# A change to a kernel

A Trainium2 kernel in raw Bass. Each change is traced through the code before it is run; then its result is given, and at the end why.

## The inputs

From the reference program:

~~~python
kernel_name = 'mk_gnn_preln_d4_gnn_r32_810ac8'
~~~

The reference program's inputs, by name, type and shape:

~~~text
x: float32 [3125, 64]
src: int32 [103125]
dst: int32 [103125]
edge_attr_64: float32 [103125, 64]
edge_attr_8: float32 [103125, 8]
edge_weight: float32 [103125]
L0_gnn_W: float32 [64, 64]
L0_gnn_a: float32 [1, 128]
L0_gnn_ln_gamma: float32 [64]
L0_gnn_ln_beta: float32 [64]
L1_gnn_Wk1: float32 [64, 64]
L1_gnn_Wk2: float32 [64, 64]
L1_gnn_Wk3: float32 [64, 576]
L1_gnn_Wv1: float32 [64, 64]
L1_gnn_Wv2: float32 [64, 64]
L1_gnn_Wv3: float32 [64, 576]
L1_gnn_W_logit: float32 [128, 4]
L1_gnn_W_out: float32 [576, 64]
L2_gnn_W: float32 [64, 64]
L2_gnn_a_src: float32 [64]
L2_gnn_a_dst: float32 [64]
L2_gnn_b: float32 [64]
L3_gnn_attn_w: float32 [128]
~~~

## The kernel

This version passes the check below. Parts that the changes do not touch are left out, as marked.

~~~python
from contextlib import ExitStack, contextmanager
import concourse.bass as bass
from concourse import mybir
P = 128
N, D, E = 3125, 64, 103125
NB = -(-N // P)
NP = NB * P
W = 808
K = 4
T = W // K
TW = K * P
S = 8
PAD_SRC, PAD_DST = NP, NP - 1
GE = 512
GN = P * W // GE
G1 = GN - P
KE = GE // P
WD = 20
WN = -(-N // WD)
BW = NB * WD
SL = 360
WIDE = 16
assert GN + WN - 1 <= SL and SL % 8 == 0
COLS = 512
NJ = -(-N // COLS)
CROW = 3126
CSIZE = NP * N
FAR = 1.0e9
BIG = 1.0e30
EPS = 1e-5
HEADS = ((0, 10), (10, 28), (28, 46), (46, 64))
ORDER = (0, 2, 1, 3)
HROWS = NP + P
C_ID, C_SEL, C_NID = 0, P, P + 4 * P
C_AFTER, C_WRAP = C_NID + NB, C_NID + NB + P
C_ALL = C_WRAP + P
C_GROUP = C_ALL + COLS
C_END = C_GROUP + 6
class Steps:
    def __init__(self, eng, sem):
        self.eng, self.sem, self.n, self.var = eng, sem, 0, None
    def ran(self, ins):
        ins.then_inc(self.sem, 1)
        self.n += 1
    def settle(self):
        if self.var is None:
            if self.n:
                self.eng.wait_ge(self.sem, self.n)
        else:
            self.eng.wait_ge(self.sem, self.var + self.n)
    def do(self, ins):
        self.ran(ins)
        self.settle()
    @contextmanager
    def loop(self, trips, steps):
        n = self.n
        with self.eng.Fori(0, trips) as i:
            self.var = i * steps
            yield i
            assert self.n - n == steps, (self.n - n, steps)
        self.var, self.n = None, n + trips * steps
def build(nc, x_in, src_in, dst_in, dst_before, dst_after, ea64, ea8, ew, w0, a0, gam, bet, wk1, wk2, wk3, wv1, wv2, wv3,
          wlog, wout, w2, a2s, a2d, b2, aw3, const, out):
    F32, BF16, F16, I32 = mybir.dt.float32, mybir.dt.bfloat16, mybir.dt.float16, mybir.dt.int32
    ALU, ACT, AX = mybir.AluOpType, mybir.ActivationFunctionType, mybir.AxisListType.X
    c_flat = nc.dram_tensor("c_flat", (CSIZE, 1), F32).ap()
    c_rows = c_flat.rearrange("(b p f) o -> b p (f o)", b=NB, p=P)
    c_cols = c_flat.rearrange("(b p f) o -> p b (f o)", b=NB, p=P)
    slots = nc.dram_tensor("slots", (P * SL, BW), F32).ap()
    slots_v = slots.rearrange("(p s) f -> p s f", p=P)
    mask_rows = nc.dram_tensor("mask_rows", (NB, P, N), BF16).ap()
    h_table = nc.dram_tensor("h_table", (HROWS, D), F32).ap()
    placed = nc.dram_tensor("placed", (P * W + NP, D), F32).ap()
    placed_v = placed[0:P * W, :].rearrange("(p c) f -> p (c f)", p=P)
    xs_dump = nc.dram_tensor("xs_dump", (P, W * D), F32).ap()
    sh_rows = nc.dram_tensor("sh_rows", (2, 3 * S, P * W), BF16).ap()
    hs_dump = nc.dram_tensor("hs_dump", (T, D, TW), F32).ap()
    run_rows = nc.dram_tensor("run_rows", (P * W, D), F32).ap()
    run_v = run_rows.rearrange("(p c) f -> p (c f)", p=P)
    with ExitStack() as ctx:
        def sb(name, shape, dt=F32):
            return ctx.enter_context(nc.sbuf_tensor(name, shape, dt))
        def sem(name):
            return ctx.enter_context(nc.semaphore(name))
# ... lines 85 to 93 left out
        srci = sb("srci", [P, W], I32)
        dsti = sb("dsti", [P, W], I32)
        same_prev = sb("same_prev", [P, W])
        same_next = sb("same_next", [P, W])
        exist = sb("exist", [P, NB])
        first_end = sb("first_end", [P, 1], I32)
# ... lines 100 to 114 left out
        ARENA = 34624
        arena = sb("arena", [P, ARENA])
        firstc = sb("firstc", [P, 2])
        lowest = sb("lowest", [P, 1])
        cnt, cnt_in, row_f = (sb(n, [P, NB])[:, :] for n in ("cnt", "cnt_in", "row_f"))
        class Carve:
            def __init__(self):
                self.at = 0
            def __call__(self, cols, dt=F32):
                words = cols if dt in (F32, I32) else -(-cols // 2)
                assert self.at + words <= ARENA, (self.at, words)
                v = arena[:, self.at:self.at + words]
                self.at += words
                return v if dt == F32 else v.bitcast(dt)
# ... lines 129 to 138 left out
        lowf, keyf = (cb(2 * GE).rearrange("p (h n) -> p h n", h=2) for _ in range(2))
        dprev = cb(W, I32)
        dnext = cb(W, I32)
        walkc = cb(C_END - C_ALL)
        iota, group_c = walkc[:, 0:COLS], walkc[:, COLS:COLS + 6]
# ... lines 144 to 165 left out
        cmp3 = big_m
        zeros = m_row[:, 0:CROW]
        found = [m_row[:, i * W:(i + 1) * W].bitcast(I32) for i in range(3)]
        junk_b = m_row[:, 3 * W:3 * W + W // 2].bitcast(BF16)
# ... lines 170 to 191 left out
        def stage():
            c = Carve()
            c.at = stage_at
            return c
# ... lines 196 to 239 left out
        banks = ctx.enter_context(nc.psum_tensor("banks", [P, 8 * COLS], F32))
# ... lines 241 to 243 left out
        dve_steps = sem("dve_steps")
        loaded, wloaded, consts = sem("loaded"), sem("wloaded"), sem("consts")
        setup_d, setup_p, setup_a = sem("setup_d"), sem("setup_p"), sem("setup_a")
        walk_in, key_ps, key_sb = sem("walk_in"), sem("key_ps"), sem("key_sb")
        hot_ready = sem("hot_ready")
# ... lines 249 to 253 left out
        relaid_out = [sem(f"relaid_out{i}") for i in range(2)]
        placed_zeroed, placed_out, seed_in = sem("placed_zeroed"), sem("placed_out"), sem("seed_in")
        counted, shifted = sem("counted"), sem("shifted")
        first_in = [sem(f"first_in{i}") for i in range(2)]
# ... lines 258 to 302 left out
        def barrier(eng, k):
            eng.drain().then_inc(phase, 1)
            eng.wait_ge(phase, 5 * k)
        def at(sem_, value, eng):
            if not (isinstance(value, int) and value <= 0):
                eng.wait_ge(sem_, value)
        def fence(eng, go):
            eng.sem_inc(go, 1)
        block = ctx.enter_context(nc.Block())
        def each(first, last, body):
            for b in range(first, last):
                body(b, b % 4, b // 4, b // 2)
        @block.sync
        def _(sp):
# ... lines 317 to 325 left out
            sp.dma_start(cst[:, :], const[:, 0:C_ALL]).then_inc(consts, 16)
            sp.dma_start(srci[:, :], src_in).then_inc(loaded, 16)
            sp.dma_start(dsti[:, :], dst_in).then_inc(loaded, 16)
            sp.dma_start(dprev, dst_before).then_inc(loaded, 16)
            sp.dma_start(dnext, dst_after).then_inc(loaded, 16)
            sp.wait_ge(setup_d, 1)
            sp.dma_start(x[:, 0:NB - 1, :], x_in[0:(NB - 1) * P, :].rearrange("(b p) f -> p b f", p=P)).then_inc(loaded, 16)
            sp.dma_start(x[0:N - (NB - 1) * P, NB - 1, :], x_in[(NB - 1) * P:N, :]).then_inc(loaded, 16)
            sp.dma_start(wtmp[:, 0, :], w0).then_inc(wloaded, 16)
            sp.dma_start(wtmp[:, 1, :], w2).then_inc(wloaded, 16)
            with nc.allow_non_contiguous_dma(reason="columns of 64 numbers"):
                for k in range(2):
                    sp.dma_start(vtmp[:, 0, k:k + 1], a0[0, k * D:(k + 1) * D].rearrange("(d o) -> d o", o=1)).then_inc(wloaded, 16)
                sp.dma_start(vtmp[:, 1, 0:1], a2s.rearrange("(d o) -> d o", o=1)).then_inc(wloaded, 16)
                sp.dma_start(vtmp[:, 1, 1:2], a2d.rearrange("(d o) -> d o", o=1)).then_inc(wloaded, 16)
                for k in range(2):
                    sp.dma_start(main[:, 2, D + k:D + k + 1], aw3[k * D:(k + 1) * D].rearrange("(d o) -> d o", o=1)).then_inc(wloaded, 16)
            for dest, row in ((gamb, gam), (betb, bet), (b2b, b2)):
                sp.dma_start(dest[:, :], row.rearrange("(o d) -> o d", o=1).to_broadcast([P, D])).then_inc(wloaded, 16)
            sp.wait_ge(setup_d, 2)
            sp.dma_start(h_table[NP:HROWS, :], zeros[:, 0:D]).then_inc(table_out, 16)
            def flush(q, par):
                sp.wait_ge(summed, q * 4 + 4)
                if not isinstance(q, int):
                    fence(sp, sp_go)
                sp.dma_start(slots_v[:, bass.ds(q * 4, 4), :], fbuf[par]).then_inc(flushed[par], 16)
            for i in range(SL // 8):
                for par in range(2):
                    flush(i * 2 + par, par)
            for i in range(-(-WN // WIDE)):
                n = min(WIDE * WD, N - i * WIDE * WD)
                for half, (lo, nb) in enumerate(((0, 13), (13, 12))):
                    sp.wait_ge(relaid_sb, 2 * i + half + 1)
                    sp.dma_start(c_cols[:, lo:lo + nb, i * WIDE * WD:i * WIDE * WD + n],
                                 relaid[half][:, 0:nb * WIDE * WD].rearrange("p (b f) -> p b f", b=nb)[:, :, 0:n]).then_inc(relaid_out[half], 16)
            for half in range(2):
                sp.wait_ge(relaid_out[half], 16 * -(-WN // WIDE))
            barrier(sp, 1)
            def load_pass(rows, tiles, arrived, used, base):
                n = len(tiles)
                def one(b, r, quarter=None, half=None):
                    if not (isinstance(b, int) and b < n):
                        sp.wait_ge(used, b + (base + 1 - n))
                        if not isinstance(b, int):
                            fence(sp, sp_go)
                    sp.dma_start(tiles[r % n], rows[bass.ds(b, 1), :, :].rearrange("o p f -> (o p) f")).then_inc(arrived[r % n], 16)
                for b in range(n):
                    one(b, b)
                each(n, NB, one)
            def load4(b, r):
                sp.dma_start(ctile4[r % 4], c_rows[bass.ds(b, 1), :, :].rearrange("o p f -> (o p) f")).then_inc(c4_in[r % 4], 16)
            def store_mask(b, r):
                sp.wait_ge(masked, b + 1)
                if not isinstance(b, int):
                    fence(sp, sp_go)
                sp.dma_start(mask_rows[bass.ds(b, 1), :, :].rearrange("o p f -> (o p) f"), mask[r % 2]).then_inc(mask_out[r % 2], 16)
            def turn4(b, r, quarter, half):
                store_mask(b, r)
                sp.wait_ge(p_ready, b - 1)
                if not isinstance(b, int):
                    fence(sp, sp_go)
                load4(b + 2, r + 2)
# ... lines 388 to 424 left out
            def p1_load(t, par):
                sp.dma_start(eat[par], ea64[bass.ds(t, 1), :, :].rearrange("o p f -> (o p) f")).then_inc(ea_in[par], 16)
            def p1_first(t, par):
                sp.dma_start(first[par], placed_v[:, bass.ds(t * (K * D), K * D)]).then_inc(first_in[par], 16)
            def p1_components(t, par):
                for k in range(2):
                    sp.dma_start(sht[par][D * k:D * k + 3 * S, :], sh_rows[0, :, bass.ds(t * TW, TW)]).then_inc(sht_in[par], 16)
            def p1_rows(t, par, n):
                sp.wait_ge(gathered[par], n)
                sp.dma_start(xs_dump[:, bass.ds(t * (K * D), K * D)], xs[par]).then_inc(xs_out[par], 16)
            def p1_value(t, par):
                sp.wait_ge(h2v_sb, t + 1)
                sp.dma_start(hs_dump[bass.ds(t, 1), :, :].rearrange("o d n -> (o d) n"), h2v[par][0:D, :]).then_inc(hs_out[par], 16)
            full = K * 16
            def p1_turn(t, par, n, more=2):
                p1_rows(t, par, n)
                if more > 1:
                    sp.wait_ge(u_ready, t + 1)
                    p1_first(t + 2, par)
                if more:
                    sp.wait_ge(h1_ps, t)
                    p1_load(t + 1, 1 - par)
                sp.wait_ge(tb_ps, t * 4 - 4)
                p1_components(t, par)
                p1_value(t - 1, 1 - par)
# ... lines 450 to 473 left out
            def p2_rows(t, par):
                sp.dma_start(xs2[par], xs_dump[:, bass.ds(t * (K * D), K * D)]).then_inc(tile_in[par], 16)
            def p2_hidden(t, par):
                for k in range(2):
                    sp.dma_start(hv[par][k * D:(k + 1) * D, :], hs_dump[bass.ds(t, 1), :, :].rearrange("o p f -> (o p) f")).then_inc(hidden_in[par], 16)
                    sp.dma_start(sht2[par][D * k:D * k + 3 * S, :], sh_rows[1, :, bass.ds(t * TW, TW)]).then_inc(hidden_in[par], 16)
            def p2_store(t, par):
                sp.wait_ge(run_sb, t + 1)
                sp.dma_start(run_v[:, bass.ds(t * (K * D), K * D)], run[par]).then_inc(run_out[par], 16)
            def p2_turn(t, par, store=True, rows=True):
                sp.wait_ge(y_ps, t * 5 - 5)
                p2_hidden(t, par)
                if store:
                    p2_store(t - 3, 1 - par)
                if rows:
                    sp.wait_ge(xa_sb, t)
                    p2_rows(t + 1, 1 - par)
# ... lines 491 to 517 left out
        def _(pool):
            for par in range(2):
                pool.wait_ge(flushed[par], 16 * (SL // 8))
            pool.wait_ge(placed_zeroed, 16 * -(-W * D // CROW))
            pool.wait_ge(table_out, 16)
            for i in range(-(-WN // WIDE)):
                if i >= 2:
                    pool.wait_ge(relaid_sb, 2 * i - 2)
                for w in range(i * WIDE, min(i * WIDE + WIDE, WN)):
                    pool.indirect_dma_start(out=win[i % 2][:, (w % WIDE) * BW:(w % WIDE + 1) * BW], out_offset=None, in_=slots,
                                            in_offset=bass.IndirectOffsetOnAxis(ap=slot_i[:, w:w + 1], axis=0)).then_inc(win_in[i % 2], 16)
                if i == 1:
                    pool.wait_ge(rows_ready, 1)
                for b in range(3 * i - 3, min(3 * i, NB)) if i else ():
                    if b >= 3:
                        pool.wait_ge(row_counted, b - 2)
# ... lines 534 to 542 left out
            pool.indirect_dma_start(out=seed[:, :], out_offset=None, in_=h_table,
                                    in_offset=bass.IndirectOffsetOnAxis(ap=dsti[:, 0:1], axis=0)).then_inc(seed_in, 16)
            for v in (wb, wl, k3[4], wo[4], wo[5], sht[0], sht[1]):
                z = pool.memset(v, 0.0)
            z.then_inc(setup_p, 1)
            def p1_gather(t, par, n):
                if n is not None:
                    pool.wait_ge(xs_out[par], n * 16)
                    pool.wait_ge(u_ready, t - 1)
                pool.wait_ge(idx_ready, t + 1)
                if not isinstance(t, int):
                    fence(pool, pool_go)
                for k in range(K):
                    pool.indirect_dma_start(out=xs[par][:, k * D:(k + 1) * D], out_offset=None, in_=h_table,
                                            in_offset=bass.IndirectOffsetOnAxis(ap=gidx[par][:, k:k + 1], axis=0)).then_inc(gathered[par], 16)
# ... lines 558 to 567 left out
            def p2_xa(t, par, n):
                pool.wait_ge(tile_in[par], n)
                if not (isinstance(t, int) and t < 2):
                    pool.wait_ge(xa_ps, t - 1)
                    fence(pool, pool_go)
                ac = logit[:, bass.ds(t * K, K), :]
                o = xa[par].rearrange("p (c f) -> p c f", c=K)
                i0 = xs2[par].rearrange("p (c f) -> p c f", c=K)
                for hd, (lo, hi) in enumerate(HEADS):
                    pool.tensor_tensor(o[:, :, lo:hi], i0[:, :, lo:hi], ac[:, :, hd:hd + 1].to_broadcast([P, K, hi - lo]), ALU.mult)
                pool.tensor_tensor(x0[par].rearrange("p (c f) -> p c f", c=K), i0, ac[:, :, 0:1].to_broadcast([P, K, D]), ALU.mult).then_inc(xa_sb, 1)
            p2_xa(0, 0, 16)
# ... lines 580 to 595 left out
        def _(pe):
            pe.wait_ge(setup_d, 3)
            def over_groups(dest, left, right):
                for h, n in enumerate((P, G1)):
                    last = pe.matmul(dest, left(h, n), right[h][0:n, :], start=h == 0, stop=h == 1)
                return last
            def select(bank, of, k):
                over_groups(ps[bank][:, 0:SL], lambda h, n: of[0:n, h, k * P:(k + 1) * P], chosen).then_inc(key_ps, 1)
# ... lines 604 to 614 left out
            def step(s, r):
                pe.wait_ge(hot_ready, s + 1)
                pe.wait_ge(left_ready, s + 1)
                at(summed, s - 1, pe)
                if not isinstance(s, int):
                    fence(pe, pe_go)
                for k in range(KE):
                    last = pe.matmul(ps[4 + r % 2][:, 0:BW], row_hot[r][:, k * P:(k + 1) * P], col_hot[r][:, k * BW:(k + 1) * BW],
                                     start=k == 0, stop=k == KE - 1)
                last.then_inc(counted_ps, 1)
# ... lines 625 to 630 left out
            pe.wait_ge(consts, 16)
            pe.wait_ge(setup_d, 4)
            pe.matmul(ps[0][:, 0:P], ones[:, :], diag0, start=True, stop=True).then_inc(setup_a, 1)
            pe.wait_ge(wloaded, 16 * 11)
            for k in range(2):
                last = pe.transpose(ps[1 + k][0:D, 0:D], wtmp[:, k, :], ident[0:D, 0:D])
            last.then_inc(setup_a, 1)
            pe.wait_ge(setup_d, 5)
            pe.matmul(ps[3][0:D, 0:2], wtmp[:, 0, :], vtmp[:, 0, :], start=True, stop=True)
            pe.matmul(ps[4][0:D, 0:2], wtmp[:, 2, :], vtmp[:, 1, :], start=True, stop=True).then_inc(setup_a, 1)
            pe.wait_ge(setup_d, 6)
            def node_stage(k, layer):
                pe.wait_ge(h_ready, layer + 1)
# ... lines 644 to 653 left out
                for j in range(NJ):
                    if j == 4:
                        pe.wait_ge(proj_sb, 4 * (k + 1))
                    n = min(COLS, NP - j * COLS)
                    pe.matmul(ps[(4 + j) % 8][:, 0:n], vrep[:, k, :], ht[:, j * COLS:j * COLS + n], start=True, stop=True).then_inc(brow_ps, 1)
            def sums(base, rows):
                def body(b, par, i):
                    pe.wait_ge(p_ready, b + (base + 1))
                    if not isinstance(b, int):
                        fence(pe, pe_go)
                    for j in range(NJ):
                        n = min(COLS, N - j * COLS)
                        last = pe.matmul(ps[j][0:rows, 0:n], lw[par][:, 0:rows], ptile[par][:, j * COLS:j * COLS + n],
                                         start=isinstance(b, int) and b == 0, stop=isinstance(b, int) and b == NB - 1)
                    last.then_inc(pv_done, 1)
# ... lines 669 to 674 left out
            def back(k, rows):
                pe.wait_ge(ot_sb, NJ * (k + 1))
                pe.wait_ge(ot_clear, k + 1)
                for b in range(NB):
                    last = pe.transpose(ps[b // 7][:, (b % 7) * rows:(b % 7 + 1) * rows], ot[0:rows, b * P:(b + 1) * P], ident[0:rows, 0:rows])
                    if b % 7 == 6 or b == NB - 1:
                        last.then_inc(agg_ps, 1)
# ... lines 682 to 692 left out
            def p1(t, par, front, heavy, late, n, m=None):
                q = 1 - par
                wait = lambda s_, v: at(s_, v, pe)
                def guard():
                    if not isinstance(t, int):
                        fence(pe, pe_go)
                def tb(j):
                    wait(bt_sb, (t - 1) * 4 + j - 1)
                    if j == 0:
                        pe.wait_ge(sht_in[q], m * 32)
                    guard()
                    rows = slice(D * (j % 2), D * (j % 2 + 1))
                    pe.matmul(ps[5 + j % 2][:, :], sel[rows, j, :], sht[q][rows, :], start=True, stop=True).then_inc(tb_ps, 1)
                def kmm(j):
                    wait(bt_sb, (t - 1) * 4 + j + 1)
                    guard()
                    for k in range(2):
                        last = pe.matmul(ps[7][k * D:(k + 1) * D, 0:TW // 2], k3[j], bt[j][:, k * (TW // 2):(k + 1) * (TW // 2)], start=j == 0, stop=j == 3)
                    if j == 3:
                        last.then_inc(yk_ps, 1)
# ... lines 713 to 722 left out
                if late:
                    wait(prod_sb, t - 1)
                    wait(lg_sb, t - 2)
                    wait(ut_sb, min(t, T) if isinstance(t, int) else t)
                    guard()
                    for g in range(2):
# ... lines 729 to 771 left out
            def flip(n, out_rows, src, cols):
                pe.wait_ge(chain_d, n)
                pe.transpose(out_rows, src, ident[0:cols, 0:cols]).then_inc(chain_p, 1)
            flip(1, ps[0][0:4, 0:P], repl[:, 0:4], P)
            flip(2, ps[1][0:4, 0:P], repl[:, 4:8], P)
            for k in range(4):
                flip(3 + 2 * k, ps[2][0:4, 0:P], tail4[:, :], P)
                lo = 0 if k % 2 == 0 else 1
                flip(4 + 2 * k, ps[3][:, 0:4], chainr[0:4, lo:lo + P], 4)
            barrier(pe, 5)
            def p2(t, par, front, heavy, late, n=None):
                q = 1 - par
                wait = lambda s_, v: at(s_, v, pe)
                def guard():
                    if not isinstance(t, int):
                        fence(pe, pe_go)
                def tb(j, tile, v):
                    rows = slice(D * (j % 2), D * (j % 2 + 1))
                    pe.matmul(ps[3 + j % 2][:, :], sel[rows, j, :], v[rows, :], start=True, stop=True).then_inc(tv_ps, 1)
                def y(j):
                    rows = slice(j % 2 * D, (j % 2 + 1) * D)
                    if j < 4:
                        last = pe.matmul(ps[5 + j % 2][:, :], v3[j][rows, :], hv[q][rows, :], start=True, stop=True)
                    else:
                        for half in range(2):
                            last = pe.matmul(ps[1][half * D:(half + 1) * D, 0:TW // 2], v3[4][rows, 0:D],
                                             hv[q][rows, half * (TW // 2):(half + 1) * (TW // 2)], start=True, stop=True)
                    last.then_inc(y_ps, 1)
                def om(j):
                    for k in range(2):
                        if j < 4:
                            last = pe.matmul(ps[2][k * D:(k + 1) * D, 0:TW // 2], wo[j], vt[j][:, k * (TW // 2):(k + 1) * (TW // 2)], start=j == 0, stop=False)
                        else:
                            last = pe.matmul(ps[2][k * D:(k + 1) * D, 0:TW // 2], wo[4 + k], vt[4], start=False, stop=True)
                    return last
# ... lines 807 to 870 left out
            for k, layer in enumerate((2, 3)):
# ... lines 872 to 878 left out
                for j in range(NJ):
                    n = min(COLS, NP - j * COLS)
                    pe.wait_ge(diag_sb, NJ * k + j + 1)
                    pe.matmul(ps[j][:, 0:n], ones[:, :], m_row[:, j * COLS:j * COLS + n], start=True, stop=True).then_inc(mrow_ps, 1)
                pe.wait_ge(mrow_sb, NJ * (k + 1))
                sums(NB * (1 + k), D + 1)
                back(1 + k, D + 1)
                barrier(pe, 8 + k)
        @block.scalar
        def _(act):
            def deviation(n):
                act.wait_ge(ln_var, n)
                act.activation(stat[:, 3, :], stat[:, 2, :], ACT.Sqrt, bias=eps[:, :], scale=1.0 / D).then_inc(ln_std, 1)
            def node_stage(k):
                for j in range(NJ):
                    n = min(COLS, NP - j * COLS)
                    act.wait_ge(ht_ps, NJ * k + j + 1)
                    act.activation(ht[:, j * COLS:j * COLS + n], ps[j][0:D, 0:n], ACT.Copy).then_inc(ht_sb, 1)
                for j in range(NJ):
                    n = min(COLS, NP - j * COLS)
                    act.wait_ge(brow_ps, NJ * k + j + 1)
                    act.activation(brow[:, j * COLS:j * COLS + n], ps[(4 + j) % 8][:, 0:n], ACT.Copy).then_inc(brow_sb, 1)
            def evac(k, rows):
                act.wait_ge(pv_done, NB * (k + 1))
                for j in range(NJ):
                    n = min(COLS, N - j * COLS)
                    act.activation(ot[0:rows, j * COLS:j * COLS + n], ps[j][0:rows, 0:n], ACT.Copy).then_inc(ot_sb, 1)
            act.wait_ge(setup_d, 2)
            for lo in range(0, W * D, CROW):
                n = min(CROW, W * D - lo)
                act.dma_start(placed_v[:, lo:lo + n], zeros[:, 0:n]).then_inc(placed_zeroed, 16)
            act.wait_ge(left_go, 1)
            def distance(s, r):
                at(left_ready, s - 3, act)
                for k in range(3):
                    last = act.activation(apart[r % 4][:, k * P:(k + 1) * P], iota16[:, 0:P], ACT.Abs, bias=minus_key[:, k, bass.ds(s, 1)])
                last.then_inc(apart_sb, 1)
            def left(s, r):
                act.wait_ge(apart_sb, s + 1)
                at(counted_ps, s - 3, act)
                act.activation(row_hot[r][:, 0:3 * P], apart[r], ACT.Relu, bias=ones[:, 0:1], scale=-1.0).then_inc(left_ready, 1)
            distance(0, 0)
            for s in range(8):
                distance(s + 1, (s + 1) % 4)
                left(s, s % 4)
            for i in range(SL // 8 - 2):
                for j in range(8):
                    distance(i * 8 + (9 + j), (j + 1) % 4)
                    left(i * 8 + (8 + j), j % 4)
            for s in range(SL - 8, SL):
                if s + 1 < SL:
                    distance(s + 1, (s + 1) % 4)
                left(s, s % 4)
            deviation(1)
            node_stage(0)
            act.wait_ge(placed_zeroed, 16 * -(-W * D // CROW))
            barrier(act, 1)
            def l0_mask(b, r, quarter, half):
                act.wait_ge(c4_in[r], quarter * 16 + 16)
                if not (isinstance(b, int) and b < 2):
                    act.wait_ge(row_maxed, b - 1)
                    act.wait_ge(mask_out[r % 2], half * 16)
                act.activation(mask[r % 2], ctile4[r], ACT.Relu, bias=big[:, :], scale=-BIG).then_inc(masked, 1)
            def l0_score(b, r):
                act.wait_ge(bias_ready, b + 1)
                at(exp_ready, b - 1, act)
                act.activation(stile[r % 2], brow[:, 0:N], ACT.Identity, bias=mx[r][:, 0:1], scale=0.2).then_inc(scored, 1)
            def l0_exp(b, r):
                act.wait_ge(arg_ready, b + 1)
                at(pv_done, b - 1, act)
                act.activation(ptile[r % 2], stile[r % 2], ACT.Exp).then_inc(exp_ready, 1)
            def l0_turn(b, r, quarter, half):
                l0_exp(b, r)
                l0_score(b + 2, (r + 2) % 4)
                l0_mask(b + 3, (r + 3) % 4, quarter + (r + 3) // 4, half + (r % 2 + 3) // 2)
# ... lines 954 to 971 left out
            def keep_logits(t):
                at(lg_ps, t - 1, act)
                act.activation(logit[:, bass.ds((t - 2) * K, K), :].rearrange("p (g c) h -> p g (c h)", g=2), ps[0][:, 256:256 + P].rearrange("p (g n) -> p g n", g=2)[:, :, 0:8], ACT.Copy).then_inc(lg_sb, 1)
# ... lines 975 to 1034 left out
            for k, layer in enumerate((2, 3)):
                deviation(4 + k)
                node_stage(1 + k)
                for j in range(NJ):
                    n = min(COLS, NP - j * COLS)
                    act.wait_ge(mrow_ps, NJ * k + j + 1)
                    act.activation(big_m[:, j * COLS:j * COLS + n], ps[j][:, 0:n], ACT.Copy).then_inc(mrow_sb, 1)
                def score(b, r):
                    act.activation(stile4[r], big_m[:, 0:N], ACT.Identity,
                                   bias=proj[:, bass.ds(b, 1), D:D + 1].rearrange("p b f -> p (b f)")).then_inc(scored, 1)
                def exp(b, r):
                    act.wait_ge(arg_ready, b + (NB * (1 + k) + 1))
                    at(pv_done, b + (NB * (1 + k) - 1), act)
                    act.activation(ptile[r % 2], stile4[r], ACT.Exp).then_inc(exp_ready, 1)
                def turn(b, r, quarter, half):
                    exp(b, r)
                    act.wait_ge(exp_ready, b + (NB * (1 + k) + 1))
                    score(b + 4, r)
# ... lines 1053 to 1064 left out
        def _(dve):
            st = Steps(dve, dve_steps)
            do, ran, settle = st.do, st.ran, st.settle
            V = nc.vector
            def signal(s_):
                dve.drain().then_inc(s_, 1)
            ran(V.memset(x[:, :, :], 0.0))
            signal(setup_d)
            ran(V.memset(zeros, 0.0))
            signal(setup_d)
            ran(V.memset(ones[:, :], 1.0))
            ran(V.memset(minus, -float(WD)))
# ... lines 1077 to 1081 left out
            ran(V.tensor_scalar(iota20, iota, float(WD), None, ALU.mult))
            ran(V.tensor_copy(out=iota16, in_=iota))
            settle()
            for h_, r in halves:
                ran(V.scalar_tensor_tensor(lowf[r, h_, :], blki[r, h_, :], -float(P), sgi[r, h_, :], ALU.mult, ALU.add))
                ran(V.scalar_tensor_tensor(keyf[r, h_, :], blki[r, h_, :], float(WD), dgf[r, h_, :], ALU.mult, ALU.add))
                ran(V.tensor_tensor(limit[r, h_:h_ + 1], dgf[r, h_, GE - 1:GE], group_c[r, h_:h_ + 1], ALU.add))
                ran(V.tensor_tensor(limit_before[r, h_:h_ + 1], last_dst[r, h_:h_ + 1], group_c[r, 2 + h_:3 + h_], ALU.add))
                ran(V.tensor_tensor(limit_end[r, h_:h_ + 1], dgf[r, h_, GE - 1:GE], group_c[r, 4 + h_:5 + h_], ALU.add))
            settle()
            for h_, r in halves:
                ran(V.tensor_scalar(passed[h_][r, :], iota20[r, 0:SL], limit[r, h_:h_ + 1], None, ALU.is_gt))
                ran(V.tensor_scalar(ended[h_][r, :], iota20[r, 1:WN + 1], limit_end[r, h_:h_ + 1], None, ALU.is_gt))
            settle()
            for h_, r in halves:
                ran(V.scalar_tensor_tensor(chosen[h_][r, :], iota20[r, 0:SL], limit_before[r, h_:h_ + 1], passed[h_][r, :], ALU.is_gt, ALU.subtract))
            signal(setup_d)
            ran(V.memset(big[:, :], BIG))
            ran(V.memset(eps[:, :], EPS))
            for v in (lw[0], lw[1]):
                ran(V.memset(v[:, D:D + 1], 1.0))
            dve.wait_ge(consts, 16)
            ran(V.tensor_scalar(row0, nid[:, 0:1], float(SL), None, ALU.mult))
            ran(V.tensor_copy(out=sel[:, :, :], in_=cst[:, C_SEL:C_SEL + 4 * P].rearrange("p (j m) -> p j m", j=4)))
            dve.wait_ge(loaded, 16 * 6)
            ran(V.tensor_tensor(same_prev[:, :], dsti[:, :], dprev, ALU.is_equal))
            ran(V.tensor_tensor(same_next[:, :], dsti[:, :], dnext, ALU.is_equal))
            ran(V.tensor_copy(out=firstc[:, 0:1], in_=dsti[:, 0:1]))
            settle()
            dve.wait_ge(key_ps, 1)
            V.tensor_tensor(base20, ps[7][:, 0:SL], iota20[:, 0:SL], ALU.add).then_inc(key_sb, 1)
            V.scalar_tensor_tensor(slot_i[:, :], ps[6][:, 0:WN], row0, iota[:, 0:WN], ALU.add, ALU.add).then_inc(key_sb, 1)
            dve.wait_ge(key_sb, 2)
            for k in range(KE):
                dve.wait_ge(key_ps, 2 + k)
                V.tensor_tensor(offset[:, k, :], ps[k][:, 0:SL], base20, ALU.subtract).then_inc(key_sb, 1)
            for k in range(KE):
                dve.wait_ge(key_ps, 6 + k)
                ran(V.tensor_tensor(col_key[:, k, :], ps[4 + k][:, 0:SL], base20, ALU.subtract))
            ran(V.memset(keep[:, 0:1], 0.0))
            ran(V.tensor_tensor(keep[:, 1:SL], base20[:, 1:SL], base20[:, 0:SL - 1], ALU.is_equal))
            dve.wait_ge(key_sb, 6)
            do(V.tensor_scalar(outside, offset, -float(WD - 1), 0.0, ALU.add, ALU.max))
            do(V.scalar_tensor_tensor(outside, offset, -1.0, outside, ALU.mult, ALU.max))
            ran(V.scalar_tensor_tensor(col_key, outside, 2000.0, col_key, ALU.mult, ALU.add))
            for k in range(KE):
                dve.wait_ge(key_ps, 10 + k)
                if k < 3:
                    ran(V.tensor_scalar(minus_key[:, k, :], ps[k][:, 0:SL], -1.0, None, ALU.mult))
                else:
                    ran(V.tensor_copy(out=row_key[:, k, :], in_=ps[k][:, 0:SL]))
            settle()
            signal(left_go)
            def hot(s, r):
                at(counted_ps, s - 3, dve)
                for k in range(3, KE):
                    V.tensor_scalar(row_hot[r][:, k * P:(k + 1) * P], iota16[:, 0:P], row_key[:, k, bass.ds(s, 1)], None, ALU.is_equal)
                for k in range(KE):
                    made = V.tensor_scalar(col_hot[r][:, k * BW:(k + 1) * BW], iota16[:, 0:BW], col_key[:, k, bass.ds(s, 1)], None, ALU.is_equal)
                made.then_inc(hot_ready, 1)
            def total(s, j, n):
                if j % 4 == 0 and n is not None:
                    dve.wait_ge(flushed[j // 4], n)
                dve.wait_ge(counted_ps, s + 1)
                at(summed, s, dve)
                if isinstance(s, int) and s == 0:
                    add = V.tensor_copy(out=fbuf[0][:, 0, :], in_=ps[4][:, 0:BW])
                else:
                    add = V.scalar_tensor_tensor(fbuf[j // 4][:, j % 4, :], fbuf[(j - 1) % 8 // 4][:, (j - 1) % 4, :], keep[:, bass.ds(s, 1)],
                                                 ps[4 + j % 2][:, 0:BW], ALU.mult, ALU.add)
                add.then_inc(summed, 1)
            hot(0, 0)
            hot(1, 1)
            for s in range(8):
                hot(s + 2, (s + 2) % 4)
                total(s, s, None)
            for i in range(SL // 8 - 2):
                for j in range(8):
                    hot(i * 8 + (10 + j), (j + 2) % 4)
                    total(i * 8 + (8 + j), j, i * 16 + 16)
            for s in range(SL - 8, SL):
                if s + 2 < SL:
                    hot(s + 2, (s + 2) % 4)
                total(s, s % 8, 16 * (SL // 8 - 1))
            ran(V.tensor_scalar(diag0, ident, firstc[:, 0:1], None, ALU.mult))
            do(V.scalar_tensor_tensor(junk_w, dsti[:, :], firstc[:, 0:1], ones[:, 0:1].to_broadcast([P, W]), ALU.is_equal, ALU.mult, accum_out=firstc[:, 1:2]))
            do(V.scalar_tensor_tensor(firstc[:, 1:2], nid[:, 0:1], float(W), firstc[:, 1:2], ALU.mult, ALU.add))
            do(V.tensor_scalar(firstc[:, 1:2], firstc[:, 1:2], -1.0, None, ALU.add))
            ran(V.tensor_copy(out=first_end[:, :], in_=firstc[:, 1:2]))
            ran(V.tensor_reduce(out=nfull[:, 0:1], in_=same_prev[:, :], op=ALU.min, axis=AX))
            ran(V.tensor_reduce(out=nfull[:, 1:2], in_=same_next[:, :], op=ALU.min, axis=AX))
            signal(setup_d)
            dve.wait_ge(setup_a, 1)
            ran(V.tensor_copy(out=frow, in_=ps[0][:, 0:P]))
            settle()
            c3_ = cmp3.rearrange("p (b n) -> p b n", b=NB)
            do(V.tensor_tensor(c3_, frow.rearrange("p (o n) -> p o n", o=1).to_broadcast([P, NB, P]),
                               nid.rearrange("p (b o) -> p b o", o=1).to_broadcast([P, NB, P]), ALU.is_le))
            do(V.tensor_reduce(out=cnt, in_=c3_, op=ALU.add, axis=AX))
            do(V.tensor_scalar(row_f, cnt, -1.0, 0.0, ALU.add, ALU.max))
            do(V.tensor_copy(out=row_i[:, :], in_=row_f))
            signal(rows_ready)
            dve.wait_ge(setup_a, 2)
            ran(V.tensor_copy(out=main[:, 0, 0:D], in_=ps[1][0:D, 0:D]))
            ran(V.tensor_copy(out=wtmp[:, 2, :], in_=ps[2][0:D, 0:D]))
            ran(V.tensor_copy(out=main[:, 1, 0:D], in_=wtmp[:, 1, :]))
            ran(V.tensor_copy(out=main[:, 2, 0:D], in_=ident[0:D, 0:D]))
            signal(setup_d)
            dve.wait_ge(setup_a, 3)
            ran(V.tensor_copy(out=main[:, 0, D:D + 2], in_=ps[3][0:D, 0:2]))
            ran(V.tensor_copy(out=main[:, 1, D:D + 2], in_=ps[4][0:D, 0:2]))
            settle()
            for k in range(3):
                ran(V.tensor_scalar(vrep[:, k, :], ones[0:D, :], main[:, k, D + 1:D + 2], None, ALU.mult))
            signal(setup_d)
            def bc(v):
                return v.rearrange("p (b o) -> p b o", o=1).to_broadcast([P, NB, D])
            def norm(src, dest, n, relu=0):
                do(V.tensor_reduce(out=stat[:, 0, :], in_=src, op=ALU.add, axis=AX))
                do(V.tensor_scalar(stat[:, 1, :], stat[:, 0, :], 1.0 / D, None, ALU.mult))
                do(V.tensor_tensor(dest, src, bc(stat[:, 1, :]), ALU.subtract))
                do(V.tensor_tensor(tmp_n[:, :, :], dest, dest, ALU.mult))
                V.tensor_reduce(out=stat[:, 2, :], in_=tmp_n[:, :, :], op=ALU.add, axis=AX).then_inc(ln_var, 1)
                dve.wait_ge(ln_std, n)
                do(V.reciprocal(out=stat[:, 0, :], in_=stat[:, 3, :]))
                do(V.tensor_tensor(dest, dest, bc(stat[:, 0, :]), ALU.mult))
                if relu:
                    V.tensor_scalar(dest, dest, 0.0, None, ALU.max).then_inc(h_ready, 1)
                    dve.wait_ge(h_ready, relu)
            def node_stage(k, layer):
                norm(x[:, :, :], h[:, :, :], (1, 3, 4, 5)[layer], layer + 1)
                for g in range(4):
                    n = min(7, NB - 7 * g)
                    dve.wait_ge(proj_ps, 4 * k + g + 1)
                    V.tensor_copy(out=proj[:, 7 * g:7 * g + n, :], in_=ps[g][:, 0:n * (D + 2)].rearrange("p (b f) -> p b f", b=n)).then_inc(proj_sb, 1)
                dve.wait_ge(proj_sb, 4 * (k + 1))
                dve.wait_ge(brow_sb, NJ * (k + 1))
            node_stage(0, 0)
            for i in range(-(-WN // WIDE)):
                n = min(WIDE, WN - i * WIDE)
                dve.wait_ge(win_in[i % 2], 16 * (WIDE * (i // 2) + n))
                w4 = win[i % 2].rearrange("p (w b d) -> p b w d", w=WIDE, b=NB)
                for half, (lo, nb) in enumerate(((0, 13), (13, 12))):
                    if i:
                        dve.wait_ge(relaid_out[half], 16 * i)
                    o4 = relaid[half][:, 0:nb * WIDE * WD].rearrange("p (b w d) -> p b w d", b=nb, w=WIDE)
                    V.tensor_copy(out=o4[:, :, 0:n, :], in_=w4[:, lo:lo + nb, 0:n, :]).then_inc(relaid_sb, 1)
                for b in range(3 * i - 3, min(3 * i, NB)) if i else ():
                    dve.wait_ge(row_found[b % 3], 16 * (b // 3 + 1))
                    at(row_counted, b, dve)
# ... lines 1232 to 1239 left out
            do(V.tensor_tensor(exist[:, :], cnt, ps[3][:, 0:NB], ALU.subtract))
            do(V.tensor_scalar(exist[:, :], exist[:, :], 1.0, None, ALU.min))
            do(V.tensor_scalar(cnt, cnt, -1.0, 0.0, ALU.add, ALU.max))
            do(V.tensor_copy(out=end_i[:, :], in_=cnt))
# ... lines 1244 to 1264 left out
            def l0_mid(b, r):
                dve.wait_ge(scored, b + 1)
                V.scalar_tensor_tensor(stile[r % 2], brow[:, 0:N], mx[r][:, 1:2], stile[r % 2], ALU.add, ALU.max).then_inc(arg_ready, 1)
            def l0_back(b, r):
                at(pv_done, b - 1, dve)
                dve.wait_ge(exp_ready, b + 1)
                m, par = mx[r], r % 2
                ran(V.scalar_tensor_tensor(ptile[par], ptile[par], 1.0, ctile4[r], ALU.min, ALU.mult, accum_out=m[:, 3:4]))
                settle()
                do(V.tensor_scalar(m[:, 2:3], m[:, 3:4], 0.0, m[:, 3:4], ALU.is_equal, ALU.add))
                do(V.reciprocal(out=m[:, 2:3], in_=m[:, 2:3]))
                V.tensor_scalar(lw[par][:, 0:D], proj[:, bass.ds(b, 1), 0:D].rearrange("p b f -> p (b f)"), m[:, 2:3], None, ALU.mult).then_inc(p_ready, 1)
            def l0_turn(b, r, quarter, half):
                l0_top(b + 2, (r + 2) % 4, lambda: l0_mid(b + 1, (r + 1) % 4))
                l0_back(b, r)
            do(V.tensor_reduce(out=lowest[:, :], in_=brow[:, 0:N], op=ALU.min, axis=AX))
            l0_top(0, 0)
            l0_top(1, 1)
# ... lines 1283 to 1289 left out
            def collect(k, rows):
                for g in range(4):
                    n = min(7, NB - 7 * g)
                    dve.wait_ge(agg_ps, 4 * k + g + 1)
                    ran(V.tensor_copy(out=agg[:, 7 * g:7 * g + n, 0:rows], in_=ps[g][:, 0:n * rows].rearrange("p (b f) -> p b f", b=n)))
                settle()
            def row_bc(v):
                return v.rearrange("p (o f) -> p o f", o=1).to_broadcast([P, NB, D])
            def clear_tail(k):
                dve.wait_ge(pv_done, NB * (k + 1))
                V.memset(ot[:, N:NP], 0.0).then_inc(ot_clear, 1)
# ... lines 1301 to 1310 left out
            def split_components():
                dve.wait_ge(split_in, 16)
                do(V.tensor_tensor(square, raw, raw, ALU.mult))
                for v, (high, mid, low) in zip((square, raw), parts):
                    V.tensor_copy(out=high, in_=v).then_inc(split_sb, 1)
                    dve.wait_ge(split_sb, 1 if v is square else 4)
                    do(V.tensor_tensor(v, v, high, ALU.subtract))
                    V.tensor_copy(out=mid, in_=v).then_inc(split_sb, 1)
                    dve.wait_ge(split_sb, 2 if v is square else 5)
                    V.tensor_tensor(low, v, mid, ALU.subtract).then_inc(split_sb, 1)
# ... lines 1321 to 1332 left out
            def fill(t, par, c):
                if c == 0:
                    before, keep = (seed[:, :], None) if isinstance(t, int) and t == 0 else (xd[1 - par][:, (K - 1) * D:K * D], 0)
                    if keep is None:
                        return V.tensor_copy(out=xd[par][:, 0:D], in_=before)
                else:
                    before = xd[par][:, (c - 1) * D:c * D]
                return V.scalar_tensor_tensor(xd[par][:, c * D:(c + 1) * D], before, same_prev[:, bass.ds(t * K + c, 1)],
                                              first[par][:, c * D:(c + 1) * D], ALU.mult, ALU.add)
            def both(t, par, n):
                dve.wait_ge(gathered[par], n)
                at(ut_ps, t - 1, dve)
                V.tensor_tensor(u[par], xs[par], xd[par], ALU.mult).then_inc(u_ready, 1)
            def indices(t, par):
                V.tensor_copy(out=gidx[par][:, :], in_=srci[:, bass.ds(t * K, K)]).then_inc(idx_ready, 1)
# ... lines 1348 to 1350 left out
                def times(j):
                    wait(tb_ps, (t - 1) * 4 + j + 1)
                    wait(h2k_sb, t)
                    wait(yk_ps, t - 1)
                    V.tensor_tensor(bt[j], ps[5 + j % 2][:, :], h2k[q], ALU.mult).then_inc(bt_sb, 1)
# ... lines 1356 to 1399 left out
            def flipped():
                exchange[0] += 1
                signal(chain_d)
                dve.wait_ge(chain_p, exchange[0])
# ... lines 1404 to 1409 left out
            ran(V.tensor_copy(out=gate_b[0:4, :], in_=ps[1][0:4, 0:P]))
            ran(V.tensor_scalar(gate, same_prev[:, :], -1.0, BIG, ALU.add, ALU.mult))
            ran(V.tensor_scalar(last_of, same_next[:, :], -1.0, 1.0, ALU.mult, ALU.add))
            settle()
            do(V.tensor_scalar(gate_m[:, :], gate_f[0:4, :], -1.0, BIG, ALU.add, ALU.mult))
            def segments(gates, chain_gates, first, op0, op1):
# ... lines 1416 to 1425 left out
                for hd in range(4):
                    do(V.tensor_tensor_scan(fwd[hd], gates, logit[:, :, hd], carry4[:, hd:hd + 1], op0, op1))
                    do(V.tensor_tensor(fwd[hd], fwd[hd], last_of, ALU.mult))
                    do(V.tensor_tensor_scan(scan[:, ::-1], same_next[:, ::-1], fwd[hd][:, ::-1], 0.0, ALU.mult, ALU.add))
                    do(V.tensor_copy(out=tail4[:, hd:hd + 1], in_=scan[:, 0:1]))
                flipped()
# ... lines 1432 to 1437 left out
                for hd in range(4):
                    ran(V.tensor_tensor_scan(seg[:, ::-1, hd], same_next[:, ::-1], fwd[hd][:, ::-1], carry4[:, hd:hd + 1], ALU.mult, ALU.add))
                settle()
            def per_edge(v):
                return v.rearrange("p (c o) -> p c o", o=1).to_broadcast([P, W, 4])
# ... lines 1443 to 1446 left out
            do(V.tensor_tensor(logit, logit, per_edge(wedge), ALU.mult))
            segments(same_prev[:, :], gate_f[0:4, :], 0.0, ALU.mult, ALU.add)
            do(V.scalar_tensor_tensor(seg, seg, 0.0, seg, ALU.is_equal, ALU.add))
            do(V.reciprocal(out=seg, in_=seg))
            do(V.tensor_tensor(logit, logit, seg, ALU.mult))
# ... lines 1452 to 1454 left out
            def p2(t, par, heavy, late, n):
                q = 1 - par
                wait = lambda s_, v: at(s_, v, dve)
                def rows(j):
                    wait(tv_ps, (t - 1) * 4 + j + 1)
                    wait(xat_sb, t * 2)
                    wait(vt_sb, (t - 1) * 5 + j - 1)
                    V.tensor_tensor(dt_[j % 2], ps[3 + j % 2][:, :], xat[q], ALU.mult).then_inc(dt_sb, 1)
                def values(j):
                    wait(y_ps, (t - 1) * 5 + j + 1)
                    wait(dt_sb, (t - 1) * 4 + min(j, 3) + 1)
                    wait(half_ps if j < 2 else msg_ps, t - 1)
                    if j < 4:
                        V.tensor_tensor(vt[j], ps[5 + j % 2][:, :], dt_[j % 2], ALU.mult).then_inc(vt_sb, 1)
                    else:
                        V.tensor_tensor(vt[4], ps[1][:, 0:TW // 2], x0t[q], ALU.mult).then_inc(vt_sb, 1)
# ... lines 1471 to 1477 left out
                if late:
# ... lines 1479 to 1483 left out
                    for c in range(K):
                        before = run[par][:, (c - 1) * D:c * D] if c else run[q][:, (K - 1) * D:K * D]
                        step = V.scalar_tensor_tensor(run[par][:, c * D:(c + 1) * D], before, same_prev[:, bass.ds((t - 2) * K + c, 1)],
                                                      ps[7][:, c * D:(c + 1) * D], ALU.mult, ALU.add)
                        if c < K - 1:
# ... lines 1489 to 1521 left out
            for k, layer in enumerate((2, 3)):
# ... lines 1523 to 1526 left out
                def score(b):
                    return proj[:, bass.ds(b, 1), D:D + 1].rearrange("p b f -> p (b f)")
                def largest(b, r, quarter, half):
                    dve.wait_ge(mask_in[r], quarter * 16 + (16 + (7 if r == 0 else 6) * 16 * k))
                    at(maxed, b + NB * k, dve)
                    V.scalar_tensor_tensor(big_m[:, 0:N], mask4[r], score(b), big_m[:, 0:N], ALU.subtract, ALU.max,
                                           reverse0=True).then_inc(maxed, 1)
# ... lines 1534 to 1553 left out
                def mid(b, r):
                    dve.wait_ge(scored, b + (NB * (1 + k) + 1))
                    V.scalar_tensor_tensor(stile4[r], brow[:, 0:N], slope_score[:, bass.ds(b, 1)], stile4[r], ALU.add, ALU.max).then_inc(arg_ready, 1)
                def rear(b, r, half):
                    par = r % 2
                    dve.wait_ge(exp_ready, b + (1 + NB * (1 + k)))
                    dve.wait_ge(c_in[par], half * 16 + (1 + (13 - par) * k) * 16)
                    at(pv_done, b + (NB * (1 + k) - 1), dve)
                    ran(V.scalar_tensor_tensor(ptile[par], ptile[par], 1.0, ctile[par], ALU.min, ALU.mult))
                    V.tensor_scalar(lw[par][:, 0:D], proj[:, bass.ds(b, 1), 0:D].rearrange("p b f -> p (b f)"), 1.0, None, ALU.mult).then_inc(p_ready, 1)
                def turn(b, r, quarter, half):
                    mid(b + 2, (r + 2) % 4)
                    rear(b, r, half)
# ... lines 1567 to 1580 left out
                else:
                    V.tensor_scalar(h[:, :, :], agg[:, :, 0:D], 0.0, None, ALU.min).then_inc(act_q, 1)
                    dve.wait_ge(act_a, 3)
                    do(V.tensor_scalar(tmp_n[:, :, :], tmp_n[:, :, :], -1.0, None, ALU.add))
# ... lines 1585 to 1590 left out
_INPUTS = ("x", "src", "dst", "dst_before", "dst_after", "edge_attr_64", "edge_attr_8", "edge_weight",
# ... lines 1592 to 1595 left out
def kernel(**inputs):
# ... lines 1597 to 1599 left out
    def rows(a, fill, shape):
        a = np.asarray(a)
        full = np.full((P * W,) + a.shape[1:], fill, a.dtype)
        full[:E] = a
        return full.reshape(shape)
# ... lines 1605 to 1632 left out
    for name in _INPUTS:
        a = np.ascontiguousarray(arrays[name])
        feed[f"in_{name}"] = a
        args.append(nc.dram_tensor(f"in_{name}", a.shape, mybir.dt.from_np(a.dtype), kind="ExternalInput").ap())
    out = nc.dram_tensor("out", (N, D), mybir.dt.float32, kind="ExternalOutput").ap()
# ... lines 1638 to 1640 left out
~~~

## The check

Each version is built for the chip and then run in the instruction-level simulator with its race detector on. The run must end, and the outputs must be finite and agree with the reference within bounds. A version can fail by a data race, a semaphore race, a deadlock, NaN or inf, wrong values, a read of memory that it has not written, or a refusal by the build. The simulator fills memory that was never written with NaN and refuses most reads of bytes that still belong to an earlier tile.

## Change 1, to the kernel above

~~~diff
--- before.py
+++ after.py
@@ -352,6 +352,10 @@
             for i in range(SL // 8):
                 for par in range(2):
                     flush(i * 2 + par, par)
+                lo = i * CROW
+                if lo < W * D:
+                    n = min(CROW, W * D - lo)
+                    sp.dma_start(placed_v[:, lo:lo + n], zeros[:, 0:n]).then_inc(placed_zeroed, 16)
             for i in range(-(-WN // WIDE)):
                 n = min(WIDE * WD, N - i * WIDE * WD)
                 for half, (lo, nb) in enumerate(((0, 13), (13, 12))):
@@ -903,10 +907,6 @@
                 for j in range(NJ):
                     n = min(COLS, N - j * COLS)
                     act.activation(ot[0:rows, j * COLS:j * COLS + n], ps[j][0:rows, 0:n], ACT.Copy).then_inc(ot_sb, 1)
-            act.wait_ge(setup_d, 2)
-            for lo in range(0, W * D, CROW):
-                n = min(CROW, W * D - lo)
-                act.dma_start(placed_v[:, lo:lo + n], zeros[:, 0:n]).then_inc(placed_zeroed, 16)
             act.wait_ge(left_go, 1)
             def distance(s, r):
                 at(left_ready, s - 3, act)
@@ -1103,10 +1103,6 @@
             dve.wait_ge(consts, 16)
             ran(V.tensor_scalar(row0, nid[:, 0:1], float(SL), None, ALU.mult))
             ran(V.tensor_copy(out=sel[:, :, :], in_=cst[:, C_SEL:C_SEL + 4 * P].rearrange("p (j m) -> p j m", j=4)))
-            dve.wait_ge(loaded, 16 * 6)
-            ran(V.tensor_tensor(same_prev[:, :], dsti[:, :], dprev, ALU.is_equal))
-            ran(V.tensor_tensor(same_next[:, :], dsti[:, :], dnext, ALU.is_equal))
-            ran(V.tensor_copy(out=firstc[:, 0:1], in_=dsti[:, 0:1]))
             settle()
             dve.wait_ge(key_ps, 1)
             V.tensor_tensor(base20, ps[7][:, 0:SL], iota20[:, 0:SL], ALU.add).then_inc(key_sb, 1)
@@ -1115,6 +1111,10 @@
             for k in range(KE):
                 dve.wait_ge(key_ps, 2 + k)
                 V.tensor_tensor(offset[:, k, :], ps[k][:, 0:SL], base20, ALU.subtract).then_inc(key_sb, 1)
+            dve.wait_ge(loaded, 16 * 6)
+            ran(V.tensor_tensor(same_prev[:, :], dsti[:, :], dprev, ALU.is_equal))
+            ran(V.tensor_tensor(same_next[:, :], dsti[:, :], dnext, ALU.is_equal))
+            ran(V.tensor_copy(out=firstc[:, 0:1], in_=dsti[:, 0:1]))
             for k in range(KE):
                 dve.wait_ge(key_ps, 6 + k)
                 ran(V.tensor_tensor(col_key[:, k, :], ps[4 + k][:, 0:SL], base20, ALU.subtract))
~~~

### Trace

1. Hunks in order.
   - Sync engine: inside the `SL // 8` flush loop, iterations with `lo = i * CROW < W * D` now issue `sp.dma_start(placed_v[:, lo:lo + n], zeros[:, 0:n]).then_inc(placed_zeroed, 16)`.
   - Scalar engine: the same DMAs and their `act.wait_ge(setup_d, 2)` are removed.
   - Vector engine: `dve.wait_ge(loaded, 16 * 6)` and three `ran` instructions (writing `same_prev`, `same_next`, `firstc[:, 0:1]`) leave the place before `settle()`.
   - Vector engine: they reappear after the `offset` loop and before the `col_key` loop.

2. Is the count of zeroing DMAs kept? `W * D` = 51712 and CROW = 3126. The old range gives ceil(51712/3126) = 17. New: i = 0 has lo 0, i = 8 has lo 25008, i = 16 has lo 50016 and n = 1696, i = 17 has lo 53142 and issues none. The loop has 45 trips, so 17 DMAs cover every column once, giving 272. Both waits use `16 * -(-W * D // CROW)` = 272, so they are met only by the full sum.

3. Is `zeros` written before the sync queue reads it? `sp.wait_ge(setup_d, 2)` precedes `h_table[NP:HROWS, :]` and stands above the flush loop. The second `signal(setup_d)` follows `V.memset(zeros, 0.0)` with a drain. The removed scalar wait is thus matched on the new queue.

4. `zeros` is `m_row[:, 0:CROW]`, shared with `found` and part of `junk_b`. Can the later reads now meet a writer? The printed pool block begins with `pool.wait_ge(placed_zeroed, ...)` before any gather, so the row gathers cannot overwrite `m_row` earlier, and the DVE count of rows waits on `row_found`. Later writers follow barrier 1; the scalar engine still waits for 272 before `barrier(act, 1)`. In the old code too the DMA completions were awaited by the counting stage through pool, so printed ordering between it and these reads has not weakened.

5. Can the wait on `placed_zeroed` now cycle? Iteration 16 needs flush 33, i.e. `summed >= 136`. The totals need hot, left and matmul steps, plus `flushed`; none of these printed steps waits for `placed_zeroed`. Pool waits for all `flushed` increments first anyway. The 17th DMA precedes the relay loop, so no sync instruction waiting on pool stands ahead of it. The zeroing DMAs use a separate semaphore, so `flushed[par]` keeps its counts. No cycle.

6. Is the sync engine a legal issuer, and is DRAM ordered? The Trainium skill's page on DMA places plain copies on SP or ACT. Scatter into `placed` comes after pool's 272, while no semaphore value is read as completion of one DMA.

7. Does scalar lose something it needs from `setup_d >= 2`? Its next line is `act.wait_ge(left_go, 1)`, signalled by DVE after both memsets, `minus_key`, a settle and a drain. That is a stronger order.

8. Vector hunk: does the old `settle()` still cover `row0`? Yes: `ran(...row0...)` stays above it, before `slot_i` reads `row0`. The `loaded` sum is 4 index loads plus 2 of `x` = 96; `x` loads need only `setup_d` 1, so waiting later cannot deadlock.

9. Who reads the moved outputs first? `firstc` is read by `diag0` after all totals; `same_prev` by `nfull` after that. Between them, `do(...outside...)` waits for every `dve_steps` increment, the three included, and the number of `ran` calls is unchanged. Pool's use of `dsti[:, 0:1]` follows `flushed`, which follows `summed`, which follows the moved wait.

10. Does anything overwrite `dprev` or `dnext` before the new read? Between old and new places `base20`, `slot_i` and `offset` are written. `lowf`, `keyf`, `dprev`, `dnext`, `walkc` are successive carvings, hence mutually disjoint. The carving of `base20`, `offset` and `col_key` is in left-out lines, so an overlap is neither shown nor excluded; printed lines give no conflict. Act's `row_hot` writes come after `left_go`, which follows a settle covering the reads.

11. Does the delay disturb PSUM? The moved instructions touch SBUF only; `ps[4 + k]` is still read after `key_ps >= 6 + k`, and `key_sb` increments keep their order.

12. Forecast: a pass. The riskiest new access is the late read of `zeros`, closed by `pool.wait_ge(placed_zeroed, ...)`. The residue is unseen aliasing of `dprev`/`dnext` with the key buffers, which would show as a race or wrong values.

Verdict before the run: it passes the check (chance of passing: 82 in 100).

### Result

The version passed the check. It also gave the right result on a Trainium2 chip.

## Why change 1 passed

A near version failed with a data race:

~~~text
RaceCondition: Single-core race (core 0)
WRITE(arena) without proper synchronization with prior op READ(arena) which is DVE instruction #2212, but this WRITE is only synchronized with DVE instructions through #2211. The current op is SDMA packets on SWDGE queue 0 (qPoolDynamic) engines 0,1,2,3,4,5,6,7,8,9,10,11,12,13,14,15 (#12 on engine 0).
Prior Instruction I-42243 : DVE TensorTensor wait:S[loaded]>=96 out=[dt.float32@same_prev_set:[[808, 128], [1, 808]]] in=[dt.int32@dsti_set:[[808, 128], [1, 808]], dt.int32@arena_set+9344:[[34624, 128], [1, 808]]] op=AluOpType.is_equal  update:S[dve_steps]++1
[cut]
~~~

From that version to this one:

~~~diff
--- before.py
+++ after.py
@@ -1112,4 +1112,8 @@
                 dve.wait_ge(key_ps, 2 + k)
                 V.tensor_tensor(offset[:, k, :], ps[k][:, 0:SL], base20, ALU.subtract).then_inc(key_sb, 1)
+            dve.wait_ge(loaded, 16 * 6)
+            ran(V.tensor_tensor(same_prev[:, :], dsti[:, :], dprev, ALU.is_equal))
+            ran(V.tensor_tensor(same_next[:, :], dsti[:, :], dnext, ALU.is_equal))
+            ran(V.tensor_copy(out=firstc[:, 0:1], in_=dsti[:, 0:1]))
             for k in range(KE):
                 dve.wait_ge(key_ps, 6 + k)
@@ -1160,8 +1164,4 @@
                     hot(s + 2, (s + 2) % 4)
                 total(s, s % 8, 16 * (SL // 8 - 1))
-            dve.wait_ge(loaded, 16 * 6)
-            ran(V.tensor_tensor(same_prev[:, :], dsti[:, :], dprev, ALU.is_equal))
-            ran(V.tensor_tensor(same_next[:, :], dsti[:, :], dnext, ALU.is_equal))
-            do(V.tensor_copy(out=firstc[:, 0:1], in_=dsti[:, 0:1]))
             ran(V.tensor_scalar(diag0, ident, firstc[:, 0:1], None, ALU.mult))
             do(V.scalar_tensor_tensor(junk_w, dsti[:, :], firstc[:, 0:1], ones[:, 0:1].to_broadcast([P, W]), ALU.is_equal, ALU.mult, accum_out=firstc[:, 1:2]))
~~~

The fragile part is the late read of `dprev` and `dnext`, which live in the arena. A Pool-queue DMA later writes those bytes; it is likely a `win[i % 2]` gather, though `win`'s carving is left out. Pool starts that work only after `pool.wait_ge(flushed[par], 16 * (SL // 8))`. Each flush waits for `summed`, so what orders Pool after DVE is the chain from the last `total` on.

In this version the comparisons stand before the `col_key` loop. The next `do(V.tensor_scalar(outside, ...))` settles every `dve_steps` increment, theirs included, before any `total` can raise `summed`. When `flushed` reaches 720 on both halves, the reads are therefore finished.

The near version put them after the last `total`. Its message shows the effect: the SWDGE write to the arena is synchronized with DVE only through #2211 (likely the last `total`), while the prior read is #2212, the `is_equal` with `wait:S[loaded]>=96` reading the arena at 9344. That is the `same_prev` line, so `dprev` is the operand. Deciding rule, from the message and code: when another engine issues the overwrite, a compute read must precede, on its own engine, the drain or the increment of a compute instruction on which the overwriter's wait rests, directly or through a chain as here.

The moved zeroing is safe too: 17 DMAs give 272, after `sp.wait_ge(setup_d, 2)`, and Pool waits for 272.

The trace in hindsight. The forecast was right. Step 9 decided it: the `do` on `outside` settles the moved reads, and Pool follows `flushed` and `summed`. It applied the second link only to `dsti[:, 0:1]`, not to the arena bytes of `dprev`.

Step 4 is false in "The printed pool block begins with `pool.wait_ge(placed_zeroed, ...)`": it begins with the `flushed` waits, as step 5 says. Its "part of `junk_b`" is also inexact: `junk_b` takes columns 2424 to 2828 of `m_row`, so all of it lies within `zeros`.

Step 10 looked for overwriters only among DVE and scalar writes and left out the Pool DMA, the one the near run exposes. Its doubt about `base20`, `offset` and `col_key`, like step 12's residue, rested on left-out carvings; the passing run shows no such conflict. Step 12 names `zeros` as riskiest, but the near version's race fell on `dprev`.

To carry over. When a read of a shared arena is moved later on its engine, find the next writer on any queue and check that the read completes before the increment that releases that writer.
